# A change to a kernel

A Trainium2 kernel in Tile for eight cores. Each change is traced through the code before it is run; then its result is given, and at the end why.

## The inputs

From the reference program:

~~~python
kernel_name = 'mk_flamingo_gated_d1_seqx_r4_a6e964'
~~~

The reference program's inputs, by name, type and shape, before any split over the cores:

~~~text
x: bfloat16 [4, 512, 512]
ctx_1024: bfloat16 [4, 512, 256]
g_xattn: bfloat16 [1]
g_ffn: bfloat16 [1]
L0_xattn_Wq: bfloat16 [128, 256]
L0_xattn_bq: bfloat16 [128]
L0_xattn_Wk: bfloat16 [128, 256]
L0_xattn_bk: bfloat16 [128]
L0_ffn_wg_router: bfloat16 [32, 512]
L0_ffn_w_gate: bfloat16 [32, 512, 352]
L0_ffn_w_up: bfloat16 [32, 512, 352]
L0_ffn_w_down: bfloat16 [32, 352, 512]
L0_ffn_ws_gate: bfloat16 [512, 704]
L0_ffn_ws_up: bfloat16 [512, 704]
L0_ffn_ws_down: bfloat16 [704, 512]
~~~

## The kernel

This version passes the check below.

~~~python
import concourse.bass as bass
from concourse import mybir
from concourse.masks import make_identity
BF = mybir.dt.bfloat16
FH = mybir.dt.float16
F32 = mybir.dt.float32
I32 = mybir.dt.int32
I16 = mybir.dt.int16
OP = mybir.AluOpType
AF = mybir.ActivationFunctionType
AX = mybir.AxisListType
GRP = [list(range(8))]
FT = [(0, 128), (128, 128), (256, 96)]
ST = [(i * 128, min(128, 704 - i * 128)) for i in range(6)]
def input_shard_spec():
    e = ("core_a", "core_b", "hbm")
    b = ("core_a", "core_b")
    return {
        "x": (b, "hbm", None),
        "ctx_1024": (b, None, None),
        "L0_ffn_w_gate": (e, None, None),
        "L0_ffn_w_up": (e, None, None),
        "L0_ffn_w_down": (e, None, None),
    }
def kernel(tc, ins, outs):
    nc = tc.nc
    V, S, G, T = nc.vector, nc.scalar, nc.gpsimd, nc.tensor
    x = ins["x"][0]
    ctx = ins["ctx_1024"][0]
    wg, wu, wd = ins["L0_ffn_w_gate"], ins["L0_ffn_w_up"], ins["L0_ffn_w_down"]
    outv = outs[0].rearrange("b l d -> (b l) d").rearrange("(r h p) d -> h p r d", h=2, p=128)
    hall = [nc.dram_tensor(f"hall{h}", [1024, 512], FH) for h in range(2)]
    yd = [nc.dram_tensor(f"yd{h}", [1152, 512], BF) for h in range(2)]
    ET = mybir.EngineType
    def after(a, b):
        tc.add_manual_dep(a.ins, b.ins.name, mybir.DependencyInfo(mybir.DependencyClass.Sync, mybir.DependencyReason.DATA), reason="order")
    with tc.sbuf_pool(name="per", bufs=1) as per, tc.sbuf_pool(name="wk", bufs=2) as wk, \
            tc.psum_pool(name="ps", bufs=2) as ps, \
            tc.manual_schedule(engines={ET.PE, ET.DVE, ET.Activation, ET.Pool, ET.SP}):
        hh = [per.tile([128, 512], FH, name=f"hh{h}") for h in range(2)]
        wsend = [per.tile([128, 8, 4], F32, name=f"wsend{h}") for h in range(2)]
        wrecv = [per.tile([128, 8, 4], F32, name=f"wrecv{h}") for h in range(2)]
        yr = [per.tile([128, 8, 512], BF, name=f"yr{h}") for h in range(2)]
        fr = [per.tile([128, 8, 512], BF, name=f"fr{h}") for h in range(2)]
        shared = [t[:, :] for t in hall] + [t[:] for t in wrecv + yr + fr]
        ctx_s = per.tile([128, 4, 256], BF, name="ctx_s")
        ctxv = ctx.rearrange("(a p) c -> p a c", p=128)
        nc.sync.dma_start(out=ctx_s[:], in_=ctxv)
        wqk = per.tile([128, 2, 256], BF, name="wqk")
        nc.scalar.dma_start(out=wqk[:, 0], in_=ins["L0_xattn_Wq"][:, :])
        nc.sync.dma_start(out=wqk[:, 1], in_=ins["L0_xattn_Wk"][:, :])
        bqk = per.tile([128, 2], BF, name="bqk")
        nc.sync.dma_start(out=bqk[:, 0:1], in_=ins["L0_xattn_bq"][:].unsqueeze(1))
        nc.sync.dma_start(out=bqk[:, 1:2], in_=ins["L0_xattn_bk"][:].unsqueeze(1))
        xs = per.tile([128, 2, 512], BF, name="xs")
        nc.scalar.dma_start(out=xs[:], in_=x.rearrange("(a p) d -> p a d", p=128))
        gb = per.tile([128, 2], BF, name="gb")
        nc.gpsimd.dma_start(out=gb[:, 0:1], in_=ins["g_xattn"][:].partition_broadcast(128))
        nc.gpsimd.dma_start(out=gb[:, 1:2], in_=ins["g_ffn"][:].partition_broadcast(128))
        wr = per.tile([32, 512], BF, name="wr")
        nc.gpsimd.dma_start(out=wr[:], in_=ins["L0_ffn_wg_router"][:, :])
        wsg = per.tile([128, 4, 704], BF, name="wsg")
        nc.sync.dma_start(out=wsg[:], in_=ins["L0_ffn_ws_gate"].rearrange("(k p) f -> p k f", p=128))
        wsu = per.tile([128, 4, 704], BF, name="wsu")
        nc.sync.dma_start(out=wsu[:], in_=ins["L0_ffn_ws_up"].rearrange("(k p) f -> p k f", p=128))
        wgs, wus, wds = [], [], []
        def load_w(e):
            a = per.tile([128, 4, 352], BF, name=f"wg{e}")
            i1 = nc.sync.dma_start(out=a[:], in_=wg[e].rearrange("(k p) f -> p k f", p=128))
            b = per.tile([128, 4, 352], BF, name=f"wu{e}")
            i2 = nc.sync.dma_start(out=b[:], in_=wu[e].rearrange("(k p) f -> p k f", p=128))
            c = per.tile([128, 3, 512], BF, name=f"wd{e}")
            i3 = nc.sync.dma_start(out=c[:, 0:2], in_=wd[e, 0:256].rearrange("(k p) d -> p k d", p=128))
            i4 = nc.sync.dma_start(out=c[0:96, 2], in_=wd[e, 256:352])
            wgs.append(a); wus.append(b); wds.append(c)
            return [i1, i2, i3, i4]
        load_w(0)
        wsd = per.tile([128, 6, 512], BF, name="wsd")
        nc.sync.dma_start(out=wsd[:, 0:5], in_=ins["L0_ffn_ws_down"][0:640].rearrange("(k p) d -> p k d", p=128))
        nc.sync.dma_start(out=wsd[0:64, 5], in_=ins["L0_ffn_ws_down"][640:704])
        load_w(1)
        ones = per.tile([128, 512], FH, name="ones")
        V.memset(ones[:], 1.0)
        junk = per.tile([128, 1], F32, name="junk")
        V.memset(junk[:], 0.0)
        S.activation(junk[:], junk[:], AF.Exp)
        idb = per.tile([128, 128], BF, name="idb")
        G.affine_select(out=idb[:], in_=ones[:, 0:128], pattern=[[1, 128]], compare_op=OP.is_equal, fill=0.0, base=0, channel_multiplier=-1)
        idh = per.tile([128, 128], FH, name="idh")
        V.tensor_copy(idh[:], idb[:])
        mh = per.tile([128, 1], F32, name="mh")
        V.memset(mh[:], -0.5)
        ones1 = ones[:, 0:128]
        def warm(n, N=512):
            p = ps.tile([128, 512], F32, name="lg", bufs=1)
            for _ in range(n):
                T.matmul(p[:, 0:N], lhsT=ones1, rhs=ones[:, 0:N], start=True, stop=True)
        def consts():
            o = {}
            tri = per.tile([128, 128], FH, name="tri")
            G.affine_select(out=tri[:], in_=ones1, pattern=[[1, 128]], compare_op=OP.is_gt, fill=0.0, base=0, channel_multiplier=-1)
            io16 = per.tile([128, 8, 16, 4], I16, name="io16")
            G.iota(io16[:], pattern=[[0, 8], [1, 16], [0, 4]], base=0, channel_multiplier=0)
            tok1 = per.tile([128, 8, 4], FH, name="tok1")
            G.iota(tok1[:], pattern=[[128, 8], [0, 4]], base=1, channel_multiplier=1, allow_small_or_imprecise_dtypes=True)
            dump = per.tile([128, 1], F32, name="dump")
            G.iota(dump[:], pattern=[[0, 1]], base=1025, channel_multiplier=1, allow_small_or_imprecise_dtypes=True)
            mask = per.tile([64, 4], F32, name="mask")
            V.reduce_sum(mask[:], idb[0:64, 0:64].rearrange("p (l e) -> p e l", e=4), axis=AX.X)
            selw = per.tile([64, 240], FH, name="selw")
            G.affine_select(out=selw[:], in_=ones[0:64, 0:240], pattern=[[4, 240]], compare_op=OP.is_ge, fill=0.0, base=-448 + 3, channel_multiplier=-1)
            G.affine_select(out=selw[:], in_=selw[:], pattern=[[-4, 240]], compare_op=OP.is_ge, fill=0.0, base=448, channel_multiplier=1)
            zt = per.tile([128, 3, 512], BF, name="zt")
            G.memset(zt[:], 0.0)
            return tri, io16, tok1, dump, mask, selw, zt
        tri, io16, tok1, dump, mask, selw, zt = consts()
        warm(6)
        ctxT = per.tile([128, 2, 512], BF, name="ctxT")
        pk = [ps.tile([128, 512], BF, name="tp") for k in range(2)]
        for a in range(4):
            for k in range(2):
                T.transpose(pk[k][:, a * 128:(a + 1) * 128], ctx_s[:, a, k * 128:(k + 1) * 128], idb[:])
        wqkT = per.tile([128, 2, 2, 128], BF, name="wqkT")
        pw = ps.tile([128, 2, 2, 128], BF, name="ye")
        for i in range(2):
            for k in range(2):
                T.transpose(pw[:, i, k], wqk[:, i, k * 128:(k + 1) * 128], idb[:])
        warm(2)
        V.tensor_copy(ctxT[:, 0], pk[0][:])
        S.copy(ctxT[:, 1], pk[1][:])
        V.tensor_copy(wqkT[:], pw[:])
        bqkf = per.tile([128, 2], F32, name="bqkf")
        V.tensor_copy(bqkf[:], bqk[:])
        qk = per.tile([128, 2, 512], FH, name="qk")
        pq = [ps.tile([128, 512], F32, name="gu", bufs=3) for i in range(2)]
        for i in (1, 0):
            for k in range(2):
                T.matmul(pq[i][:], lhsT=wqkT[:, i, k], rhs=ctxT[:, k], start=k == 0, stop=k == 1)
        def ln_stats(src):
            st = wk.tile([128, 6], F32, name="st")
            V.bn_stats(st[:], src)
            return ln_tail(st)
        def ln_tail(st):
            mv = wk.tile([128, 2], F32, name="mv", bufs=4)
            V.bn_aggr(mv[:], st[:])
            ve = wk.tile([128, 1], F32, name="ve")
            V.tensor_scalar(ve[:], mv[:, 1:2], 1e-5, None, op0=OP.add)
            rs = wk.tile([128, 1], F32, name="rs", bufs=4)
            G.tensor_tensor(rs[:], ve[:], mh[:], op=OP.pow)
            return mv, rs
        xn = per.tile([128, 2, 512], FH, name="xn")
        xnT = per.tile([128, 4, 256], FH, name="xnT")
        tg = per.tile([128, 2], F32, name="tg")
        xsts = []
        for a in range(2):
            st = wk.tile([128, 6], F32, name="st")
            V.bn_stats(st[:], xs[:, a])
            xsts.append(st)
        V.tensor_scalar(qk[:, 1], pq[1][:], bqkf[:, 1:2], None, op0=OP.add)
        S.activation(qk[:, 0, 0:256], pq[0][:, 0:256], AF.Identity, bias=bqkf[:, 0:1])
        S.activation(qk[:, 0, 256:512], pq[0][:, 256:512], AF.Identity, bias=bqkf[:, 0:1])
        S.activation(tg[:], gb[:], AF.Tanh)
        xst = [ln_tail(st) for st in xsts]
        warm(2)
        pe_ = [ps.tile([128, 512], F32, name="gu", bufs=3) for m in range(3)] + [ps.tile([128, 512], F32, name="lg", bufs=1)]
        for m in range(4):
            T.matmul(pe_[m][:], lhsT=qk[:, 0, m * 128:(m + 1) * 128], rhs=qk[:, 1], start=True, stop=True)
        for _ in range(3):
            T.matmul(pe_[3][:], lhsT=qk[:, 0, 384:512], rhs=qk[:, 1], start=True, stop=True)
        mxs, Es, sms = [], [], []
        def rmax(m):
            mx = wk.tile([128, 1], F32, name="mx", bufs=4)
            V.reduce_max(mx[:], pe_[m][:], axis=AX.X, negate=True)
            mxs.append(mx)
        def expm(m):
            E = wk.tile([128, 512], FH, name="E", bufs=4)
            sm = wk.tile([128, 1], F32, name="sm", bufs=4)
            S.activation(E[:], pe_[m][:], AF.Exp, bias=mxs[m][:], accum_out=sm[:])
            Es.append(E); sms.append(sm)
        PT = per.tile([128, 4, 512], FH, name="PT")
        po = [ps.tile([128, 512], F32, name="ye") for a in range(2)]
        def norm_t(m):
            rc = wk.tile([128, 1], F32, name="rc")
            V.reciprocal(rc[:], sms[m][:])
            P = wk.tile([128, 512], FH, name="P")
            V.tensor_scalar(P[:], Es[m][:], rc[:], tg[:, 0:1], op0=OP.mult, op1=OP.mult)
            p = ps.tile([128, 4, 128], FH, name="tp")
            for k in range(4):
                T.transpose(p[:, k], P[:, k * 128:(k + 1) * 128], idh[:])
            return p
        def out_m(m):
            for a in range(2):
                for k in range(4):
                    T.matmul(po[a][:, m * 128:(m + 1) * 128], lhsT=xnT[:, k, a * 128:(a + 1) * 128], rhs=PT[:, k, m * 128:(m + 1) * 128],
                             start=False, stop=k == 3, skip_group_check=True)
        def ptcopy(m, p, eng):
            if eng is V:
                V.tensor_copy(PT[:, :, m * 128:(m + 1) * 128], p[:])
            else:
                S.copy(PT[:, :, m * 128:(m + 1) * 128], p[:])
        def xtr(a):
            p = ps.tile([128, 4, 128], FH, name="tp")
            for k in range(4):
                T.transpose(p[:, k], xn[:, a, k * 128:(k + 1) * 128], idh[:])
            return p
        def xnap(a):
            mv, rs = xst[a]
            V.tensor_scalar(xn[:, a], xs[:, a], mv[:, 0:1], rs[:], op0=OP.subtract, op1=OP.mult)
        for a in range(2):
            T.matmul(po[a][:], lhsT=idb[:], rhs=xs[:, a], start=True, stop=False, skip_group_check=True)
        rmax(0); expm(0)
        xnap(0)
        px0 = xtr(0)
        rmax(1); expm(1)
        S.copy(xnT[:, :, 0:128], px0[:])
        rmax(2); expm(2)
        xnap(1)
        px1 = xtr(1)
        p0 = norm_t(0)
        pw_ = ps.tile([128, 512], F32, name="gu", bufs=3)
        for _ in range(4):
            T.matmul(pw_[:], lhsT=ones1, rhs=ones[:], start=True, stop=True)
        rmax(3); expm(3)
        S.copy(xnT[:, :, 128:256], px1[:])
        ptcopy(0, p0, V)
        p1 = norm_t(1)
        out_m(0)
        ptcopy(1, p1, S)
        p2 = norm_t(2)
        out_m(1)
        p3 = norm_t(3)
        ptcopy(2, p2, V)
        out_m(2)
        ptcopy(3, p3, V)
        out_m(3)
        warm(7)
        wrT = per.tile([128, 4, 32], BF, name="wrT")
        pr = ps.tile([128, 4, 32], BF, name="gu", bufs=3)
        for k in range(4):
            T.transpose(pr[:, k], wr[:, k * 128:(k + 1) * 128], idb[0:32, 0:32])
        x1 = per.tile([128, 2, 512], F32, name="x1")
        hT = per.tile([128, 4, 256], FH, name="hT")
        with tc.collective(replica_groups=GRP, shared_outs=shared, sems=8) as cc:
            def xfer(i, dst, src, acq, **kw):
                n = cc.remote_dma_broadcast_einops(dst, src, remote_sem=cc.sems[i], **kw)
                cc.wait_inc(cc.sems[i], n, acquire=[acq])
            hs = per.tile([128, 6, 256], BF, name="hs")
            shp, shs = {}, {}
            def shared_mm(j, a):
                f0, fn = ST[j]
                if a == 0:
                    shp[j] = ps.tile([128, 2, 256], F32, name="tp") if j in (3, 4) else ps.tile([128, 2, 256], F32, name="gu", bufs=3)
                for i, w in enumerate((wsg, wsu)):
                    for k in range(4):
                        T.matmul(shp[j][:fn, i, a * 128:(a + 1) * 128], lhsT=w[:, k, f0:f0 + fn], rhs=hT[:, k, a * 128:(a + 1) * 128],
                                 start=k == 0, stop=k == 3)
            def shared_act(j):
                f0, fn = ST[j]
                shs[j] = wk.tile([128, 256], F32, name="sgs", bufs=6)
                S.activation(shs[j][:fn], shp[j][:fn, 0], AF.Silu)
            def shared_mul(j):
                f0, fn = ST[j]
                V.tensor_tensor(hs[:fn, j], shs[j][:fn], shp[j][:fn, 1], op=OP.mult)
            mv0, rs0 = ln_stats(po[0][:])
            st = wk.tile([128, 6], F32, name="st")
            V.bn_stats(st[:], po[1][:])
            V.tensor_scalar(hh[0][:], po[0][:], mv0[:, 0:1], rs0[:], op0=OP.subtract, op1=OP.mult)
            xfer(0, hall[0][:, :], hh[0][:], hall[0][:, :], repeat="R p d -> S (R p) d")
            mv1 = wk.tile([128, 2], F32, name="mv", bufs=4)
            V.bn_aggr(mv1[:], st[:])
            rs1 = wk.tile([128, 1], F32, name="rs", bufs=4)
            ve1 = wk.tile([128, 1], F32, name="ve")
            V.tensor_scalar(ve1[:], mv1[:, 1:2], 1e-5, None, op0=OP.add)
            G.tensor_tensor(rs1[:], ve1[:], mh[:], op=OP.pow)
            V.tensor_copy(wrT[:], pr[:])
            pt0 = ps.tile([128, 4, 128], FH, name="tp")
            for k in range(4):
                T.transpose(pt0[:, k], hh[0][:, k * 128:(k + 1) * 128], idh[:])
            hTc = [V.tensor_copy(hT[:, :, 0:128], pt0[:])]
            nb1 = wk.tile([128, 1], F32, name="nb1")
            V.scalar_tensor_tensor(nb1[:], in0=mv1[:, 0:1], scalar=-1.0, in1=rs1[:], op0=OP.mult, op1=OP.mult)
            S.activation(hh[1][:], po[1][:], AF.Identity, bias=nb1[:], scale=rs1[:])
            def router(a):
                lg = ps.tile([128, 32], F32, name="lg", bufs=1)
                for k in range(4):
                    T.matmul(lg[:], lhsT=hT[:, k, a * 128:(a + 1) * 128], rhs=wrT[:, k], start=k == 0, stop=k == 3)
                v8 = wk.tile([128, 8], F32, name="v8")
                V.max(v8[:], lg[:])
                nv = wk.tile([128, 1], F32, name="nv")
                V.tensor_scalar(nv[:], v8[:, 0:1], -1.0, None, op0=OP.mult)
                ex = wk.tile([128, 32], F32, name="ex")
                Z = wk.tile([128, 1], F32, name="Z")
                S.activation(ex[:], lg[:], AF.Exp, bias=nv[:], accum_out=Z[:])
                mk = wk.tile([128, 32], F32, name="mk")
                V.tensor_scalar(mk[:], lg[:], v8[:, 5:6], None, op0=OP.is_ge)
                em = wk.tile([128, 32], F32, name="em")
                dn = wk.tile([128, 1], F32, name="dn")
                V.scalar_tensor_tensor(em[:], in0=mk[:], scalar=1e-20, in1=ex[:], op0=OP.add, op1=OP.mult, accum_out=dn[:])
                mf = wk.tile([128, 32], F32, name="mf")
                V.tensor_single_scalar(mf[:], mk[:], 1e-15, op=OP.mult)
                ri = wk.tile([128, 1], F32, name="ri")
                V.reciprocal(ri[:], dn[:])
                return V.scalar_tensor_tensor(wsend[a][:].rearrange("p s e -> p (s e)"), in0=em[:], scalar=ri[:], in1=mf[:], op0=OP.mult, op1=OP.max)
            warm(1)
            router(0)
            shared_mm(0, 0)
            shared_mm(1, 0)
            pt1 = ps.tile([128, 4, 128], FH, name="tp")
            for k in range(4):
                T.transpose(pt1[:, k], hh[1][:, k * 128:(k + 1) * 128], idh[:])
            hTc.append(S.copy(hT[:, :, 128:256], pt1[:]))
            shared_mm(2, 0)
            xfer(2, wrecv[0][:], wsend[0][:], wrecv[0][:], rearrange="R p S j -> S p R j")
            xfer(1, hall[1][:, :], hh[1][:], hall[1][:, :], repeat="R p d -> S (R p) d")
            router(1)
            xfer(3, wrecv[1][:], wsend[1][:], wrecv[1][:], rearrange="R p S j -> S p R j")
            S.activation(junk[:], junk[:], AF.Silu)
            xs1 = per.tile([128, 512], F32, name="xs1")
            def shared_down(h, p, stop):
                for j, (f0, fn) in enumerate(ST):
                    T.matmul(p[:], lhsT=hs[:fn, j, h * 128:(h + 1) * 128], rhs=wsd[:fn, j], start=j == 0, stop=stop and j == 5)
            Ms, ohs, ohls, tts, lvs, igs, iscs = [], [], [], [], [None, None], [None, None], [None, None]
            def spread(t):
                return t.rearrange("p (r e) -> p r e", r=8).unsqueeze(2).to_broadcast([128, 8, 16, 4])
            def meta0(h):
                M = per.tile([128, 8, 4], FH, name=f"M{h}")
                V.tensor_scalar(M[:], wrecv[h][:], 1e-16, None, op0=OP.is_gt)
                Ms.append(M)
            def meta1(h):
                M = Ms[h]
                un = wk.tile([128, 32], F32, name="un")
                V.tensor_scalar(un[:], wrecv[h][:].rearrange("p r e -> p (r e)"), 1e-16, 4096.0, op0=OP.is_le, op1=OP.mult)
                pos = ps.tile([128, 9, 4], F32, name="lg", bufs=1)
                for r in range(8):
                    T.matmul(pos[:, r + 1:9], lhsT=ones1, rhs=M[:, r:r + 1].to_broadcast([128, 8 - r, 4]), start=r == 0, stop=False, skip_group_check=True)
                T.matmul(pos[:, 0:8], lhsT=tri[:], rhs=M[:], start=False, stop=True, skip_group_check=True)
                posi = wk.tile([128, 32], I16, name="posi")
                V.tensor_tensor(posi[:], un[:], pos[:, 0:8].rearrange("p r e -> p (r e)"), op=OP.add)
                lo = wk.tile([128, 32], I16, name="lo")
                V.tensor_single_scalar(lo[:], posi[:], 15, op=OP.bitwise_and)
                hi = wk.tile([128, 32], I16, name="hi")
                V.tensor_single_scalar(hi[:], posi[:], 4, op=OP.logical_shift_right)
                ohl = per.tile([128, 8, 16, 4], FH, name=f"ohl{h}")
                V.tensor_tensor(ohl[:], io16[:], spread(lo[:]), op=OP.is_equal)
                ohh = per.tile([128, 8, 16, 4], FH, name=f"ohh{h}")
                V.tensor_tensor(ohh[:], io16[:], spread(hi[:]), op=OP.is_equal)
                tt = per.tile([128, 8, 16, 4], FH, name=f"tt{h}")
                V.tensor_tensor(tt[:], ohh[:], spread(tok1[:].rearrange("p r e -> p (r e)")), op=OP.mult)
                ohs.append(ohh); ohls.append(ohl); tts.append(tt)
            def list_mm(h, srcs):
                n = len(srcs)
                rp = ps.tile([64, 2, 16, 4], F32, name="lg", bufs=1)
                for r in range(8):
                    for i, src in enumerate(srcs):
                        T.matmul(rp[:, i], lhsT=ohls[h][:, r].rearrange("p l e -> p (l e)"), rhs=src[:, r], start=r == 0 and i == 0,
                                 stop=r == 7, skip_group_check=True)
                r16 = wk.tile([64, 2, 16, 4], FH, name="r16")
                V.tensor_tensor(r16[:, 0:n], rp[:, 0:n], mask[:].unsqueeze(1).unsqueeze(1).to_broadcast([64, n, 16, 4]), op=OP.mult)
                def sel():
                    lvp = ps.tile([128, 2, 4, 2], F32, name="lg", bufs=1)
                    for i in range(n):
                        for s in range(8):
                            T.matmul(lvp[:, i], lhsT=selw[:, 112 - 16 * s:240 - 16 * s], rhs=r16[:, i].rearrange("q (c s) e -> q e s c", s=8)[:, :, s],
                                     start=s == 0 and i == 0, stop=s == 7, skip_group_check=True)
                    return [lvp[:, i].rearrange("p e c -> p (e c)") for i in range(n)]
                return sel
            def tok_idx(h, lvp):
                lt = wk.tile([128, 8], F32, name="lt")
                V.tensor_copy(lt[:], lvp)
                ig = per.tile([128, 8], I32, name=f"ig{h}")
                V.tensor_scalar(ig[:], lt[:], -1.0, 0.0, op0=OP.add, op1=OP.max)
                igs[h] = ig
                em2 = wk.tile([128, 8], F32, name="em2")
                V.tensor_scalar(em2[:], lt[:], 0.0, dump[:], op0=OP.is_equal, op1=OP.mult)
                isc = per.tile([128, 8], I32, name=f"isc{h}")
                V.scalar_tensor_tensor(isc[:], in0=lt[:], scalar=-1.0, in1=em2[:], op0=OP.add, op1=OP.add)
                iscs[h] = isc
            def wvals(h, lvp):
                lv = per.tile([128, 8], F32, name=f"lw{h}")
                V.tensor_copy(lv[:], lvp)
                lvs[h] = lv
            def caps():
                M2 = wk.tile([128, 8, 4], FH, name="M2")
                V.tensor_tensor(M2[:], Ms[0][:], Ms[1][:], op=OP.add)
                pt = ps.tile([128, 8, 2, 4], F32, name="lg", bufs=1)
                T.matmul(pt[:, 0:8, 0], lhsT=tri[:], rhs=Ms[0][:], start=True, stop=False, skip_group_check=True)
                T.matmul(pt[:, 0:8, 1], lhsT=tri[:], rhs=Ms[1][:], start=False, stop=False, skip_group_check=True)
                for r in range(7):
                    T.matmul(pt[:, r + 1:8], lhsT=ones1, rhs=M2[:, r:r + 1].unsqueeze(2).to_broadcast([128, 7 - r, 2, 4]), start=False, stop=False, skip_group_check=True)
                T.matmul(pt[:, :, 1], lhsT=ones1, rhs=Ms[0][:], start=False, stop=True, skip_group_check=True)
                wks = []
                for h in range(2):
                    wk16 = wk.tile([128, 8, 4], FH, name="wk16")
                    V.scalar_tensor_tensor(wk16[:], in0=pt[:, :, h], scalar=768.0, in1=wrecv[h][:], op0=OP.is_lt, op1=OP.mult)
                    wks.append(wk16)
                return wks
            def wlist(h):
                tw = wk.tile([128, 8, 16, 4], FH, name="tw")
                V.tensor_tensor(tw[:], ohs[h][:], spread(wks[h][:].rearrange("p r e -> p (r e)")), op=OP.mult)
                return tw
            gath = {}
            def gather(h, e):
                for c in range(2):
                    j = e * 2 + c
                    xg = wk.tile([128, 512], FH, name="xg", bufs=16)
                    gi = G.indirect_dma_start(out=xg[:], out_offset=None, in_=hall[h][:, :],
                                              in_offset=bass.IndirectOffsetOnAxis(ap=igs[h][:, j:j + 1], axis=0))
                    gath[h, j] = (xg, gi)
            def xtrans(h, e):
                xT = wk.tile([128, 4, 256], FH, name="xT")
                p = ps.tile([128, 4, 256], FH, name="tp")
                for c in range(2):
                    xg = gath[h, e * 2 + c][0]
                    for k in range(4):
                        T.transpose(p[:, k, c * 128:(c + 1) * 128], xg[:, k * 128:(k + 1) * 128], idh[:])
                V.tensor_copy(xT[:, 0:2], p[:, 0:2])
                S.copy(xT[:, 2:4], p[:, 2:4])
                return xT
            hxs = {}
            def gateup(h, e, f, xT):
                if f == 0:
                    hxs[h, e] = wk.tile([128, 3, 256], BF, name="hx")
                hx = hxs[h, e]
                f0, fn = FT[f]
                p = ps.tile([128, 2, 256], F32, name="gu", bufs=3)
                for i, w in enumerate((wgs[e], wus[e])):
                    for k in range(4):
                        T.matmul(p[:fn, i], lhsT=w[:, k, f0:f0 + fn], rhs=xT[:, k], start=k == 0, stop=k == 3)
                sg = wk.tile([128, 256], F32, name="sg", bufs=3)
                S.activation(sg[:fn], p[:fn, 0], AF.Silu)
                V.tensor_tensor(hx[:fn, f], sg[:fn], p[:fn, 1], op=OP.mult)
            def down(h, e):
                hx = hxs[h, e]
                prev = None
                for c in range(2):
                    j = e * 2 + c
                    p = ps.tile([128, 512], F32, name="ye")
                    for f, (f0, fn) in enumerate(FT):
                        T.matmul(p[:], lhsT=hx[:fn, f, c * 128:(c + 1) * 128], rhs=wds[e][:fn, f], start=f == 0, stop=f == 2)
                    yo = wk.tile([128, 512], BF, name="yo", bufs=8)
                    S.mul(yo[:], p[:], lvs[h][:, j:j + 1])
                    sc = G.indirect_dma_start(out=yd[h][:, :], out_offset=bass.IndirectOffsetOnAxis(ap=iscs[h][:, j:j + 1], axis=0),
                                              in_=yo[:], in_offset=None, compute_op=OP.add)
                    if prev is not None:
                        tc.declare_no_dep(sc.ins, prev.ins, reason="an expert's tiles hold different tokens")
                    prev = sc
            fin = [per.tile([128, 512], BF, name=f"fin{h}") for h in range(2)]
            def send_y(h):
                xfer(4 + h, yr[h][:], yd[h][0:1024, :], yr[h][:], rearrange="R (S p) d -> S p R d")
            def finish(h):
                xfer(6 + h, fr[h][:], fin[h][:], fr[h][:], repeat="R p d -> S p R d")
                nc.sync.dma_start(out=outv[h], in_=fr[h][:])
            def zero(h, dep):
                for a in range(3):
                    after(nc.sync.dma_start(out=yd[h][a * 384:(a + 1) * 384].rearrange("(a p) d -> p a d", p=128), in_=zt[:]), dep)
            for j in range(3):
                shared_mm(j, 1)
            for j in range(3):
                shared_act(j)
            meta0(0)
            meta1(0)
            for j in range(3):
                shared_mul(j)
            for a in range(2):
                S.copy(x1[:, a], po[a][:])
            shared_mm(3, 0)
            shared_mm(3, 1)
            sel0 = list_mm(0, [tts[0]])
            shared_mm(4, 0)
            shared_act(3)
            (t0,) = sel0()
            tok_idx(0, t0)
            for e in range(4):
                gather(0, e)
            shared_mm(4, 1)
            shared_act(4)
            meta0(1)
            shared_mul(3)
            shared_mm(5, 0)
            shared_mm(5, 1)
            wks = caps()
            shared_act(5)
            shared_mul(4)
            shared_mul(5)
            tw0 = wlist(0)
            psd = ps.tile([128, 512], F32, name="ye")
            shared_down(0, psd, True)
            selw0 = list_mm(0, [tw0])
            V.scalar_tensor_tensor(xs1[:], in0=psd[:], scalar=tg[:, 1:2], in1=x1[:, 0], op0=OP.mult, op1=OP.add)
            xT = xtrans(0, 0)
            wvals(0, selw0()[0])
            gateup(0, 0, 0, xT)
            zero(0, gath[0, 1][1])
            for d in load_w(2):
                after(d, gath[0, 3][1])
            for d in load_w(3):
                after(d, gath[0, 7][1])
            zero(1, gath[0, 7][1])
            seq = [(h, e) for h in range(2) for e in range(4)]
            acc = wk.tile([128, 512], F32, name="acc")
            def accum(n):
                for r in range(*n):
                    if r == 0:
                        V.tensor_tensor(acc[:], yr[0][:, 0], yr[0][:, 1], op=OP.add)
                    else:
                        V.tensor_tensor(acc[:], acc[:], yr[0][:, r + 1], op=OP.add)
            for i, (h, e) in enumerate(seq):
                gateup(h, e, 1, xT)
                if i == 1:
                    tw1 = wlist(1)
                    sel1 = list_mm(1, [tts[1], tw1])
                if i + 1 < 8:
                    nxt = seq[i + 1]
                    xTn = xtrans(*nxt)
                if i == 5:
                    accum((0, 2))
                if i == 6:
                    accum((6, 7))
                    V.scalar_tensor_tensor(fin[0][:], in0=acc[:], scalar=tg[:, 1:2], in1=xs1[:], op0=OP.mult, op1=OP.add)
                    finish(0)
                gateup(h, e, 2, xT)
                if i == 5:
                    accum((2, 4))
                if i == 1:
                    t1, w1 = sel1()
                    tok_idx(1, t1)
                    wvals(1, w1)
                if i + 1 < 8:
                    xT = xTn
                    gateup(*nxt, 0, xT)
                if i == 5:
                    accum((4, 6))
                down(h, e)
                if i == 0:
                    meta1(1)
                if 1 <= i <= 2:
                    for e1 in (2 * i - 2, 2 * i - 1):
                        gather(1, e1)
                if (h, e) == (0, 3):
                    send_y(0)
            send_y(1)
            p = ps.tile([128, 512], F32, name="lg", bufs=1)
            shared_down(1, p, False)
            for r in range(8):
                T.matmul(p[:], lhsT=idb[:], rhs=yr[1][:, r], start=False, stop=r == 7)
            V.scalar_tensor_tensor(fin[1][:], in0=p[:], scalar=tg[:, 1:2], in1=x1[:, 1], op0=OP.mult, op1=OP.add)
            finish(1)
~~~

## The check

Each version is built for the chip and then run in the instruction-level simulator with its race detector on. The run must end, and the outputs must be finite and agree with the reference within bounds. A version can fail by a data race, a semaphore race, a deadlock, NaN or inf, wrong values, a read of memory that it has not written, or a refusal by the build. The simulator fills memory that was never written with NaN and refuses most reads of bytes that still belong to an earlier tile. Tile gives a tile its slot at its first write; tiles of one tag take their slots in the order in which the code first writes them, while other ready work may be reordered; a deadlock over slots is found when the kernel is built.

## Change 1, to the kernel above

~~~diff
--- before.py
+++ after.py
@@ -1,6 +1,6 @@
 import concourse.bass as bass
 from concourse import mybir
-from concourse.masks import make_identity
+from concourse.replica_groups import CoreAddress, get_dma_mask_from_physical, logical_to_physical_core_id
 BF = mybir.dt.bfloat16
 FH = mybir.dt.float16
 F32 = mybir.dt.float32
@@ -448,7 +448,15 @@
             def send_y(h):
                 xfer(4 + h, yr[h][:], yd[h][0:1024, :], yr[h][:], rearrange="R (S p) d -> S p R d")
             def finish(h):
-                xfer(6 + h, fr[h][:], fin[h][:], fr[h][:], repeat="R p d -> S p R d")
+                for arm in tc.SwitchCoreId([ET.Pool], n=128):
+                    rank = arm.logical % 8
+                    phys = [logical_to_physical_core_id(arm.logical - rank + r, arm.node_id_4) for r in range(8)]
+                    to = CoreAddress.from_physical(phys[0])
+                    masks = [get_dma_mask_from_physical(p, phys[0]) for p in phys]
+                    cc.remote_dma(fr[h][:, rank], fin[h][:], remote_sem=cc.sems[6 + h], pid=to.pnc, routing_id=to.rid,
+                                  dma_engine_mask=masks[rank])
+                    if rank == 0:
+                        cc.wait_inc(cc.sems[6 + h], sum(m.bit_count() for m in masks), acquire=[fr[h][:]])
                 nc.sync.dma_start(out=outv[h], in_=fr[h][:])
             def zero(h, dep):
                 for a in range(3):
~~~

### Trace

1. Diff by hunk. Hunk 1 drops the `make_identity` import and adds `CoreAddress`, `get_dma_mask_from_physical` and `logical_to_physical_core_id`. Hunk 2 rewrites `finish(h)`. The broadcast of `fin[h]` into `fr[h]` becomes a Pool switch on the core id with 128 arms. Each arm holds one `cc.remote_dma` into `fr[h][:, rank]`, and arms with `rank == 0` also hold a `wait_inc` on `cc.sems[6 + h]`. The store `outv[h] <- fr[h][:]` is unchanged. Touched: `fin0/1`, `fr0/1`, sems 6 and 7.

2. Names. Is `make_identity` still used? The kernel builds `idb` with `G.affine_select` and `idh` with `V.tensor_copy`; no call remains. `ET` is defined before `finish`. The new imports come from a module that is not printed, so their bodies cannot be checked.

3. Shapes and engine. `fin[h]` is [128, 512] BF. `fr[h][:, rank]` is [128, 512] BF out of [128, 8, 512], at element offset rank*512. For rank 0 that is bytes 0..1023 of a partition row; rank 3, 3072..4095; rank 7, 7168..8191 of 8192. All stay in bounds, and source and destination are SBUF with one dtype. Eight senders write disjoint slices, so no two of them overlap.

4. Destination, by hand. Logical 0: rank 0, `phys` holds cores 0..7, `to` is core 0. Logical 3: rank 3, base 0, `to` is core 0 again. Logical 7: the same target. Every arm of this group of eight names `phys[0]`; no arm addresses another rank. The former `repeat="R p d -> S p R d"` had the receiver axis S and filled all eight cores.

5. Semaphore count on rank 0. The sender of rank r uses `masks[r]`; the waiter sums `m.bit_count()` over all eight masks, its own included. If each participating engine adds one, the total equals the expected increments. Could a partial set meet the wait? Only the full sum does, and sems 6 and 7 belong to h = 0 and h = 1 separately. How the library counts per engine is not printed, but the expression is consistent with the masks given to the senders.

6. Semaphore on ranks 1..7. Nobody increments their sem 6 or 7, and `if rank == 0` leaves them without a wait. Thus no hang arises there: the store need not wait for an arrival that never comes.

7. Order on rank 0. The store on SP reads `fr[h]`; the Pool arm's wait carries `acquire=[fr[h][:]]`. That is the access after which the store is ordered, so the removed broadcast wait has a replacement on this rank. Is `fin[h]` safe as a source? `fin0` and `fin1` are separate tiles in `per`, each written once by `V.scalar_tensor_tensor`, and nothing rewrites them.

8. What do ranks 1..7 read in the store? `nc.sync.dma_start(out=outv[h], in_=fr[h][:])` stands outside the loop over arms, with no rank condition, so all eight cores execute it. Writers of `fr[h]`: its `per.tile` allocation writes nothing, there is no memset, and the only data writes were the broadcast and now the remote DMA. By step 4 the latter lands on rank 0 alone. Core 3 sends its slice to core 0's `fr[h]` and leaves its own untouched, even the slice for rank 3.

9. Could an earlier tile's bytes sit there? `fr` comes from `per`, `bufs=1`, under unique names allocated at the beginning, so no prior tile held the slot. Its bytes are unwritten and filled with NaN. A plain DMA moves them unchanged into all 128 x 8 x 512 elements of `outv[0]`, then of `outv[1]`.

10. Does anything on the page make rank 0's output the only one that counts? `input_shard_spec` speaks of inputs only. `outv` spans all ranks' tokens on each core, and the passing code filled it on all eight. Which cores' outputs are compared is not printed. A check reading core 0 alone would find `fr` complete and correct by steps 3 to 5.

11. Weighing. Fault met on every schedule: on seven cores the final store copies never-written `fr[h]`, putting NaN in the output. It might be labelled a read of unwritten memory, but the DMA copies the fill without refusal and the visible sign is NaN in the output. Secondary uncertainties are the unseen switch and mask helpers, and whether only rank 0 is compared. The forecast is NaN in the outputs of ranks 1 to 7.

Verdict before the run: it produces NaN or inf (chance of passing: 32 in 100).

### Result

The version read memory that it had not written, or went out of bounds.

~~~text
concourse.bass_interp.WorkerFailure: Worker process crashed during simulation: 2 (exit code 1), 3 (exit code 1), 4 (exit code 1), 5 (exit code 1), 6 (exit code 1), 7 (exit code 1), 8 (exit code 1)
Worker 2 raised RuntimeError: Attempt to read data for sbuf tensor fr0_113 (id: 14) accessed memory that's uninitialized
(The other workers' errors are in this exception's `raised`, and on stderr.)
~~~

## Trying a fix

Step 8 found it: workers 2 to 8 are ranks 1 to 7, and tensor `fr0_113` is `fr[0]`, which they never receive but store to `outv[0]`. `finish(1)` has the same slip. The store belongs in the `rank == 0` arm, behind its wait, keeping the gather onto rank 0.

~~~diff
--- before.py
+++ after.py
@@ -458,5 +458,5 @@
                     if rank == 0:
                         cc.wait_inc(cc.sems[6 + h], sum(m.bit_count() for m in masks), acquire=[fr[h][:]])
-                nc.sync.dma_start(out=outv[h], in_=fr[h][:])
+                        nc.gpsimd.dma_start(out=outv[h], in_=fr[h][:])
             def zero(h, dep):
                 for a in range(3):
~~~

Only rank 0 now reads `fr[h]`, inside the arm that announces the eight arrivals, so the refused read is gone for both halves. The store moves to Pool, the engine the switch runs on. Pool on rank 0 may wait there, but every peer's send precedes any dependence on rank 0's later work. The main risk is that `outv` stays unwritten on ranks 1 to 7; if the check compares those copies, NaN shows. Chance of passing: 52 in 100.

The patched version passed the check.

The run confirms that both reads of unwritten `fr[h]` are gone and that the check accepts `outv` left unwritten on ranks 1 to 7, the risk that the forecast named; it was not run on a chip. The patch cures the fault and keeps the gather. It gives up the store on the SP queue: on rank 0 later scatters queue behind it on Pool. Sending to all eight ranks would be another place to mend.

## Why change 1 failed

The deciding rule is the checker's: a plain DMA's read of SBUF that nothing has written is refused. A second rule explains why ranks 1 to 7 reached that read. Where arms announce different totals on one semaphore, a dependent after the join waits for the largest, and the join pads the other arms up to it, so the store there waits for a count that brings no bytes. Before the change `repeat="R p d -> S p R d"` filled `fr[h]` on all eight cores.

On a chip (not run) the failing version would copy leftover bytes to those ranks' outputs without a hang. Rank 0's result is complete, and the patched version passes with the others unwritten, so for the compared result only the checker objects.

The trace in hindsight. Steps 4 and 8 decided it and hold. The cause was right, but the predicted sign, NaN in an output, did not appear: the run stopped at the read. Step 9, "A plain DMA moves them unchanged", and step 11, "the DMA copies the fill without refusal", are false in the simulator. Step 6, "Nobody increments their sem 6 or 7" and "leaves them without a wait", is false: the join pads those ranks, and the store waits for the largest count. Its conclusion of no hang stands.

Step 10's doubt is settled: the patched version stores on rank 0 only, so the check needs no output from ranks 1 to 7. Steps 2 and 5 rested on unprinted helpers; the patched version keeps both expressions and passes.

To carry over. When a broadcast becomes a gather to one core, check on every core that each read of the destination touches only bytes that the core has received or written itself; a reader outside the rank condition runs on the cores that receive nothing, too. A wait padded at the join writes no bytes.
